# A change to a kernel

A Trainium2 kernel in raw Bass. Each change is traced through the code before it is run; then its result is given, and at the end why.

## The inputs

The reference program's inputs, by name, type and shape:

~~~text
x: float32 [4, 32, 32, 768]
L0_conv_Wqkv: float32 [768, 2304]
L0_conv_Wproj: float32 [768, 768]
L0_conv_bproj: float32 [768]
L0_conv_rel_pos_h: float32 [63, 64]
L0_conv_rel_pos_w: float32 [63, 64]
L1_conv_qkv_w: float32 [768, 2304]
L1_conv_qkv_b: float32 [2304]
L1_conv_proj_w: float32 [768, 768]
L1_conv_proj_b: float32 [768]
L1_conv_rel_pos_h: float32 [95, 64]
L1_conv_rel_pos_w: float32 [95, 64]
~~~

## The kernel

This version passes the check below. Parts that the changes do not touch are left out, as marked.

~~~python
from contextlib import ExitStack
import concourse.bass as bass
from concourse import mybir
F32 = mybir.dt.float32
F32R = mybir.dt.float32r
ALU = mybir.AluOpType
ACT = mybir.ActivationFunctionType
AX_X = mybir.AxisListType.X
P = 128
LAYERS, B, HW, C = 2, 4, 32, 768
S = HW * HW
HEADS, HD = 12, 64
PAIRS = HEADS // 2
CT = C // P
GROUPS = 32
HALF = 512
WC = 256
QKV_CHUNKS, PROJ_CHUNKS = 3 * C // WC, C // WC
CHUNKS = QKV_CHUNKS + PROJ_CHUNKS
SCALE = HD ** -0.5
EPS = 1e-5
STEPS = 8
AHEAD = 2
PROBS = 4
BA, BB, BH, BW = 4, 2, 8, 16
CHANNELS = slice(0, P, 2)
REL_W, REL_H = slice(1, P, 4), slice(3, P, 8)
MAX_ROW = 7
MAX_REL = [slice(1, P, 4), slice(3, P, 4)]
SET = 4
VH, VL = STEPS * (HD + 1), STEPS * HD
VHEAD = VH + VL
REL_BANKS = (0, 1, 2, 3, 6, 7)
ROWS = HW // 2
RECIPS = 2 * 16 * PAIRS
K_PLACE = (2, 2, 0, 1, 3, 2)
V_PLACE = (0, 1, 2, 3, 0, 3)
FIRST_MAX = {(3, 4): (0, 0), (3, 5): (0, 1), (4, 0): (0, 2), (5, 0): (0, 3), (4, 1): (0, 4), (5, 1): (0, 5), (4, 2): (0, 6),
             (5, 2): (0, 7), (5, 3): (1, 0), (4, 4): (1, 1), (4, 5): (1, 2), (5, 4): (1, 3)}
V_ORDER = [(d, k) for d in range(4) for k in range(CT)] + [(d, k) for k in range(4) for d in (4, 5)] + [
    (d, k) for d in (4, 5) for k in (4, 5)]
STAGED = [("q", m) for m in range(CT)] + [("k", 0), ("r", 0), ("r", 1), ("k", 1), ("r", 2), ("k", 2), ("r", 3), ("k", 3),
                                          ("r", 4), ("k", 4), ("r", 5), ("k", 5)]
NSTAGED = len(STAGED)
LATE = 3
ORDER = ["SSMABC"] * LATE + ["SSARBCM", "SSABMC"] + ["SSMABC"] * 3
def two_layers(nc, x, wqkv, wproj, qk_bias, v_bias, proj_bias, by_row, by_col, code_max, code_score, ident, member, member_t,
               result):
    with ExitStack() as ctx:
        def sb(name, shape, dt=F32):
            return ctx.enter_context(nc.sbuf_tensor(name, shape, dt))
        def sem(name):
            return ctx.enter_context(nc.semaphore(name))
        sums_dram = nc.dram_tensor("sums_scratch", (LAYERS * B, HEADS, S), F32, kind="Internal").ap()
        recips_dram = nc.dram_tensor("recips_scratch", (LAYERS * B, HEADS, S), F32, kind="Internal").ap()
        split_dram = {what: nc.dram_tensor(what + "_scratch", (PAIRS, P, 2, S), F32, kind="Internal").ap() for what in "qkr"}
        PART = {"q": (1, 0), "k": (0, 1), "r": (0, 1)}
        col_dram = nc.dram_tensor("col_scratch", (LAYERS, P, HW, P), F32, kind="Internal").ap()
        max_code_dram = nc.dram_tensor("max_code_scratch", (HD, S), F32, kind="Internal").ap()
        score_code_dram = nc.dram_tensor("score_code_scratch", (HD, S), F32, kind="Internal").ap()
        state = nc.dram_tensor("state_scratch", ((LAYERS + 1) * B, C, S), F32, kind="Internal").ap()
        R = sb("R", [P, 27 * S], F32R)
        def rtile(i, count=1):
            return R[:, i * S:(i + count) * S]
# ... lines 65 to 74 left out
        def wsplit(slot, low):
            o = (12 if slot else 15) * S + low * CT * WC
            return R[:, o:o + CT * WC].rearrange("p (k n) -> p k n", k=CT)
# ... lines 78 to 83 left out
        with nc.sbuf_tensor("images", [P, HEADS * VHEAD], F32) as images:
            pass
        V = sb("V", [P, HEADS * VHEAD], F32R)
        v_heads = V[:, :].rearrange("p (h r) -> p h r", h=HEADS)
        xT = images[:, 0:CT * S].rearrange("p (m s) -> p m s", m=CT)
# ... lines 89 to 91 left out
        def v_high(h):
            return V[:, h * VHEAD:h * VHEAD + VH].rearrange("p (t c) -> p t c", c=HD + 1)
        def v_low(h):
            return V[:, h * VHEAD + VH:(h + 1) * VHEAD].rearrange("p (t c) -> p t c", c=HD)
# ... lines 96 to 117 left out
        ps = ctx.enter_context(nc.psum_tensor("ps", [P, 8, HALF], F32))
        def D(i):
            return ps[:, 2 * i:2 * i + 2, :].rearrange("p a n -> p (a n)")
        own = [slice(0, HD), slice(HD, P)]
        consts = sem("consts")
# ... lines 123 to 125 left out
        x_loaded = sem("x_loaded")
        resid_loaded = sem("resid_loaded")
        y_done = sem("y_done")
        copied = sem("copied")
        codes_copied = sem("codes_copied")
        w_loaded = [sem("w_loaded0"), sem("w_loaded1")]
        primed = sem("primed")
        gate = sem("gate")
# ... lines 134 to 159 left out
        score_codes = [sem("score_codes0"), sem("score_codes1")]
# ... lines 161 to 173 left out
        pv_done = sem("pv_done")
# ... lines 175 to 188 left out
        def stage_at(what, m):
            z = STAGED.index((what, m))
            return z, [stage[z % 2][i] for i in PART[what]]
        def stage_free(engine, lb, z):
            engine.wait_ge(stage_stored[z % 2], 16 * (NSTAGED // 2 * lb + z // 2) + 16)
        def bias_out(op, r, on_act):
            at = 2 * (r % ROWS)
            bank = ps[:, REL_BANKS[r % len(REL_BANKS)], 0:2 * CT * HW]
            if r < ROWS:
                a, h = at // BH, at % BH
                out = bias_rows[0:2 * HW, :, :].rearrange("p m (a b n) -> p m a b n", a=BA, b=BB)[:, :, a, :, h * BW:(h + 2) * BW]
                in_ = bank[0:2 * HW].rearrange("p (m b n) -> p m b n", m=CT, b=BB)
            else:
                b, w = at // BW, at % BW
                out = bias_rows[2 * HW:P, :, :].rearrange("p m (a n) -> p (m a) n", a=BA)[:, :, b * BH * BW:(b + 1) * BH * BW]
                out = out.rearrange("p m (h w) -> p m h w", h=BH)[:, :, :, w:w + 2]
                in_ = bank[2 * HW:P].rearrange("p (i m h) -> p m h i", i=2, h=BH)
            return op(out, in_, ACT.Copy) if on_act else op(out, in_)
        @block.sync
        def _(sp):
            for j in range(CT):
                sp.dma_start(first_x[:, j, :], x[0, j * P:(j + 1) * P, :]).then_inc(first_loaded[j], 16)
            def load_chunk(n, layer, j):
                sp.wait_ge(ws_ready, CHUNKS * n + j + 1)
                sp.sem_inc(gate, 1)
                w, c0 = (wqkv, j * WC) if j < QKV_CHUNKS else (wproj, (j - QKV_CHUNKS) * WC)
                src = w[bass.ds(layer, 1), :, c0:c0 + WC].rearrange("a (k p) n -> p (a k) n", p=P)
                sp.dma_start(wraw[:, j % 2, :, :], src).then_inc(w_loaded[j % 2], 16)
            def store_split(lb, what, m):
                z = STAGED.index((what, m))
                sp.wait_ge(lo_staged, NSTAGED * lb + z + 1)
                sp.sem_inc(gate, 1)
                sp.dma_start(split_dram[what][m].rearrange("r l s -> r (l s)"),
                             rtile(23 + 2 * (z % 2), 2).bitcast(F32)).then_inc(stage_stored[z % 2], 16)
            def high_rows(what, p, first, count):
                return split_dram[what][bass.ds(p, 1), first:first + count, PART[what][0], :].rearrange("a r s -> r (a s)")
            def both_rows(what, p, first, count):
                return split_dram[what][bass.ds(p, 1), first:first + count].rearrange("a r l s -> (a r l) s")
            def load_max_ops(e, p):
                sp.dma_start(Qm[e][CHANNELS, :].bitcast(F32), high_rows("q", p, e * HD, HD)).then_inc(max_ops[e], 16)
                for kind in range(2):
                    sp.dma_start(Qm[e][MAX_REL[kind], :].bitcast(F32),
                                 high_rows("r", p, (2 * kind + e) * HW, HW)).then_inc(max_ops[e], 16)
                sp.dma_start(Km[e][CHANNELS, :].bitcast(F32), high_rows("k", p, e * HD, HD)).then_inc(max_ops[e], 16)
            def load_score_ops(e, p):
                sp.dma_start(K1[e][CHANNELS, :].bitcast(F32), high_rows("k", p, e * HD, HD)).then_inc(score_ops[e], 16)
                sp.dma_start(K2[e].bitcast(F32), both_rows("k", p, e * HD, HD)).then_inc(score_ops[e], 16)
                sp.dma_start(Q2[e].bitcast(F32), both_rows("q", p, e * HD, HD)).then_inc(score_ops[e], 16)
            def load_max_codes(e):
                sp.dma_start(Km[e][1:P:2, :].bitcast(F32), max_code_dram).then_inc(max_codes[e], 16)
            def load_score_codes(e):
                sp.dma_start(K1[e][1:P:2, :].bitcast(F32), score_code_dram).then_inc(score_codes[e], 16)
            def load_bias_rows(e, p, a, done):
                first = SET * e + 2 * (a % 2)
                rows = both_rows("r", p, e * HW + a * BH, BH).rearrange("r (a s) -> r a s", a=1)
                sp.dma_start(ring.bitcast(F32)[REL_H, first:first + 2, :], rows.to_broadcast([2 * BH, BB, S])).then_inc(done, 16)
            def load_set(e, p):
                dst = ring.bitcast(F32)[:, SET * e:SET * (e + 1), :]
                src = split_dram["q"][bass.ds(p, 1), e * HD:(e + 1) * HD, PART["q"][0], :].rearrange("a r s -> r a s")
                sp.dma_start(dst[CHANNELS], src.to_broadcast([HD, SET, S])).then_inc(set_loaded[e][0], 16)
                for i in range(2):
                    src = split_dram["r"][bass.ds(p, 1), (2 + e) * HW:(3 + e) * HW].rearrange("a (b r) l s -> (r l) (a b) s", b=BB)
                    sp.dma_start(dst[REL_W, 2 * i:2 * i + 2], src).then_inc(set_loaded[e][i], 16)
                    load_bias_rows(e, p, i, set_loaded[e][i])
            def next_bias_rows(e, p, n, a):
                sp.wait_ge(sc_done, STEPS * n + 2 * a - 2)
                sp.sem_inc(gate, 1)
                load_bias_rows(e, p, a, bias_loaded[e][a - 2])
            def head_rows(dram, lb, h):
                return dram[bass.ds(lb, 1), bass.ds(h, 1), :].rearrange("a h s -> (a h) s")
            def pair_rows(dram, lb, p):
                return dram[bass.ds(lb, 1), bass.ds(2 * p, 2)].rearrange("a h s -> (a h s)").rearrange("(p n) -> p n", p=P)
            def even_sums(lb, p, g):
                sp.wait_ge(out_taken, 4 * g + 4)
                sp.sem_inc(gate, 1)
                sp.dma_start(head_rows(sums_dram, lb, 2 * p),
                             attn[HD:HD + 1, bass.ds(p, 1), :].rearrange("p a s -> p (a s)")).then_inc(sum_stored[0], 16)
            def odd_sums(lb, p, g):
                sp.wait_ge(out_taken, 4 * g + 6)
                sp.sem_inc(gate, 1)
                sp.dma_start(head_rows(sums_dram, lb, 2 * p + 1), odd_out[HD:HD + 1, :]).then_inc(sum_stored[1], 16)
                sp.wait_ge(sum_stored[0], 16 * g + 32)
                sp.sem_inc(gate, 1)
                sp.dma_start(attn[HD:P, bass.ds(p, 1), :].rearrange("p a s -> p (a s)"), odd_out[0:HD, :]).then_inc(out_moved, 16)
            def load_sums(lb, p, g):
                sp.wait_ge(sum_stored[1], 16 * g + 32)
                sp.sem_inc(gate, 1)
                sp.dma_start(rs[:, :], pair_rows(sums_dram, lb, p)).then_inc(rs_loaded, 16)
            def store_recips(lb, p, g):
                sp.wait_ge(rs_ready, g + 1)
                sp.sem_inc(gate, 1)
                sp.dma_start(pair_rows(recips_dram, lb, p), rs[:, :]).then_inc(rs_stored, 16)
            def load_recips(lb, p, g):
                sp.wait_ge(rs_stored, 16 * g + 16)
                sp.sem_inc(gate, 1)
                sp.wait_ge(an_ready, g + 1)
                sp.sem_inc(gate, 1)
                for e in range(2):
                    sp.dma_start(recip[own[e], :], head_rows(recips_dram, lb, 2 * p + e).to_broadcast([HD, S])).then_inc(recip_loaded, 16)
            def pair(lb, p, first=False, max_ahead=True, last=False):
                g = PAIRS * lb + p
                n = 2 * g
                next_bias_rows(0, p, n, 2)
                if first:
                    sp.wait_ge(v_dead, CT * (lb + 1))
                    sp.sem_inc(gate, 1)
                    load_score_codes(1)
                load_score_ops(1, p)
                if not first:
                    odd_sums(lb, p - 1, g - 1)
                next_bias_rows(0, p, n, 3)
                if not first:
                    load_sums(lb, p - 1, g - 1)
                if not last:
                    sp.wait_ge(max_done, STEPS * (n + 2))
                    sp.sem_inc(gate, 1)
                    load_max_ops(1, p + 1)
                else:
                    sp.wait_ge(pv_done, STEPS * (HEADS * lb + 6) + PROBS)
                    sp.sem_inc(gate, 1)
                    sp.wait_ge(copied, 16 * (lb + 2))
                    sp.sem_inc(gate, 1)
                    sp.dma_start(xT[:, :, :], state[bass.ds(lb + 1, 1)].rearrange("a (m p) s -> p (a m) s", p=P)).then_inc(x_loaded, 16)
                if not first:
                    store_recips(lb, p - 1, g - 1)
                    load_recips(lb, p - 1, g - 1)
                if not last:
                    sp.wait_ge(sc_done, STEPS * (n + 1))
                    sp.sem_inc(gate, 1)
                    load_set(0, p + 1)
                next_bias_rows(1, p, n + 1, 2)
                if not last:
                    load_score_ops(0, p + 1)
                even_sums(lb, p, g)
                next_bias_rows(1, p, n + 1, 3)
                if max_ahead:
                    sp.wait_ge(max_done, STEPS * (n + 3))
                    sp.sem_inc(gate, 1)
                    load_max_ops(0, p + 2)
                if not last:
                    sp.wait_ge(sc_done, STEPS * (n + 2))
                    sp.sem_inc(gate, 1)
                    load_set(1, p + 1)
                else:
                    load_chunk(lb, lb // B, QKV_CHUNKS + 2)
            load_chunk(0, 0, 0)
            for dst, src in ((memb, member), (membt, member_t), (idt, ident)):
                sp.dma_start(dst[tuple([slice(None)] * len(dst.shape))], src).then_inc(consts, 16)
            load_chunk(0, 0, 1)
            sp.wait_ge(xs_ready, CT)
            sp.sem_inc(gate, 1)
            sp.dma_start(col_dram, by_col).then_inc(codes_copied, 16)
            sp.dma_start(max_code_dram, code_max).then_inc(codes_copied, 16)
            sp.dma_start(score_code_dram, code_score).then_inc(codes_copied, 16)
            sp.dma_start(state[0:1], x[0:1]).then_inc(copied, 16)
            sp.wait_ge(codes_copied, 48)
            sp.sem_inc(gate, 1)
            with sp.Fori(0, LAYERS * B) as lb:
                layer = lb // B
                sp.dma_start(qkb[:, :], qk_bias[bass.ds(layer, 1)].rearrange("a p m -> p (a m)")).then_inc(small, 16)
                sp.dma_start(vb[:, :], v_bias[bass.ds(layer, 1)].rearrange("a p m -> p (a m)")).then_inc(small, 16)
                sp.dma_start(projb[:, :], proj_bias[bass.ds(layer, 1)].rearrange("a p m -> p (a m)")).then_inc(small, 16)
                load_chunk(lb, layer, 2)
                sp.dma_start(row_table, by_row[bass.ds(layer, 1)].rearrange("a p r n -> p (a r) n")).then_inc(tables, 16)
                sp.dma_start(col_table, col_dram[bass.ds(layer, 1)].rearrange("a p r n -> p (a r) n")).then_inc(tables, 16)
                load_chunk(lb, layer, 3)
                for m in range(CT):
                    store_split(lb, "q", m)
                    if m % 2:
                        load_chunk(lb, layer, m // 2 + 4)
                store_split(lb, "k", 0)
                store_split(lb, "r", 0)
                store_split(lb, "r", 1)
                load_max_codes(0)
                load_score_codes(0)
                sp.wait_ge(stage_stored[0], 16 * (NSTAGED // 2 * lb + 4) + 16)
                sp.sem_inc(gate, 1)
                sp.wait_ge(stage_stored[1], 16 * (NSTAGED // 2 * lb + 4) + 16)
                sp.sem_inc(gate, 1)
                load_max_ops(0, 0)
                load_score_ops(0, 0)
                store_split(lb, "k", 1)
                load_chunk(lb, layer, 7)
                for m in range(2, CT):
                    store_split(lb, "r", m)
                    store_split(lb, "k", m)
                    if m == 3:
                        load_chunk(lb, layer, 8)
                load_chunk(lb, layer, 9)
                ahead = (lb + 1) % B
                sp.dma_start(state[bass.ds(ahead, 1)], x[bass.ds(ahead, 1)]).then_inc(copied, 16)
                sp.wait_ge(v_done, (CT - 1) * lb + 4)
                sp.sem_inc(gate, 1)
                load_max_codes(1)
                load_max_ops(1, 0)
                load_chunk(lb, layer, 10)
                sp.wait_ge(v_dead, CT * lb + 2)
                sp.sem_inc(gate, 1)
                load_set(0, 0)
                sp.wait_ge(max_done, STEPS * (HEADS * lb + 1))
                sp.sem_inc(gate, 1)
                load_max_ops(0, 1)
                for i in range(2):
                    sp.wait_ge(stage_stored[i], 16 * NSTAGED // 2 * (lb + 1) + 16)
                    sp.sem_inc(gate, 1)
                sp.wait_ge(v_dead, CT * lb + 4)
                sp.sem_inc(gate, 1)
                load_set(1, 0)
                pair(lb, 0, first=True)
                with sp.Fori(0, PAIRS - 3) as i:
                    pair(lb, i + 1)
                pair(lb, PAIRS - 2, max_ahead=False)
                pair(lb, PAIRS - 1, max_ahead=False, last=True)
                g = PAIRS * (lb + 1)
                odd_sums(lb, PAIRS - 1, g - 1)
                load_sums(lb, PAIRS - 1, g - 1)
                store_recips(lb, PAIRS - 1, g - 1)
                load_recips(lb, PAIRS - 1, g - 1)
                sp.wait_ge(pv_done, STEPS * HEADS * (lb + 1) + PROBS)
                sp.sem_inc(gate, 1)
                sp.dma_start(resid, state[bass.ds(lb, 1)].rearrange("a (m p) s -> p (a m) s", p=P)).then_inc(resid_loaded, 16)
                following = (lb + 1) % (LAYERS * B) // B
                load_chunk(lb + 1, following, 0)
                load_chunk(lb + 1, following, 1)
                for m in range(CT):
                    sp.wait_ge(y_evac, CT * (lb + 1) + m + 1)
                    sp.sem_inc(gate, 1)
                    for dst in (state[bass.ds(lb + B, 1), m * P:(m + 1) * P, :], result[bass.ds(lb, 1), m * P:(m + 1) * P, :]):
                        sp.dma_start(dst.rearrange("a p s -> p (a s)"), resid[:, m, :]).then_inc(stored, 16)
            sp.wait_ge(stored, 32 * CT * LAYERS * B + 16)
            sp.sem_inc(gate, 1)
        @block.tensor
        def _(pe):
            def three(out, a, b, first, last):
                pe.matmul(out, a[0], b[0], start=first, stop=False)
                pe.matmul(out, a[0], b[1], start=False, stop=False)
                return pe.matmul(out, a[1], b[0], start=False, stop=last)
            def weights_step(slot, m, k, dst):
                cols = slice(m * P, (m + 1) * P)
                for half in range(2):
                    toks = slice(half * HALF, (half + 1) * HALF)
                    last = three(dst[:, toks], (wsplit(slot, 0)[:, k, cols], wsplit(slot, 1)[:, k, cols]),
                                 (xh[k][:, toks], xl[k][:, toks]), k == 0, k == CT - 1)
                return last
            def token_group(slot, half, k, dst):
                for i in range(4):
                    toks = slice((4 * half + i) * P, (4 * half + i + 1) * P)
                    last = three(dst[:, i * WC:(i + 1) * WC], (xh[k][:, toks], xl[k][:, toks]),
                                 (wsplit(slot, 0)[:, k, :], wsplit(slot, 1)[:, k, :]),
                                 k == 0 and i % 2 == 0, k == CT - 1 and i % 2 == 1)
                return last
            def max_tile(e, g, n, j, spare=False, start=False):
                if j == 0:
                    pe.wait_ge(max_ops[e], 64 * (g + 1))
                if not (start and j < 2):
                    pe.wait_ge(max_taken, STEPS * n + j - (1 if spare else 0))
                if j == 0 and not start:
                    pe.wait_ge(row_ready, n)
                dst = D(1) if spare and j % 2 else D(2)
                for half in range(2):
                    ks = slice(half * HALF, (half + 1) * HALF)
                    last = pe.matmul(dst[:, ks], Qm[e][:, j * P:(j + 1) * P], Km[e][:, ks], start=True, stop=True)
                last.then_inc(max_done, 1)
            def max_row(n):
                pe.wait_ge(max_spread, n + 1)
                pe.matmul(ps[0:SET * STEPS, 4, 0:P], nmax_all[:, :, :].rearrange("p v t -> p (v t)"), idt[:, :],
                          start=True, stop=True).then_inc(row_done, 1)
            def scores(e, g, n, u, s, part, guarded=True):
                if part == 0:
                    if u == 0:
                        pe.wait_ge(score_ops[e], 48 * (g + 1))
                        pe.wait_ge(row_loaded[e], 16 * (g + 1 + e))
                    if u in (0, 2):
                        pe.wait_ge(set_loaded[e][u // 2], (48 - 8 * u) * (g + 1))
                    if u in (4, 6):
                        pe.wait_ge(bias_loaded[e][u // 2 - 2], 16 * (g + 1))
                    if guarded:
                        pe.wait_ge(probs_ready, 2 * s - 2)
                ks = slice(u * P, (u + 1) * P)
                for half in range(2):
                    qs = slice(half * HALF, (half + 1) * HALF)
                    out = D(u % 2)[:, qs]
                    if part == 0:
                        pe.matmul(out, K1[e][:, ks], ring[:, SET * e + u % 4, qs], start=True, stop=False)
                    else:
                        last = pe.matmul(out, K2[e][:, ks], Q2[e][:, qs], start=False, stop=True)
                if part == 1:
                    last.then_inc(sc_done, 1)
            def values(h, n, u, s, part):
                vh, vl = v_high(h), v_low(h)
                if part < 2:
                    if part == 0:
                        pe.wait_ge(probs_ready, 2 * (s + 1))
                    if u == 0:
                        pe.wait_ge(out_taken, 2 * n + part + 1)
                    qs = slice(part * HALF, (part + 1) * HALF)
                    pe.matmul(ps[0:HD + 1, 6 + part, :], vh[:, u, :], Ph[u % PROBS][:, qs], start=(u == 0), stop=False)
                    pe.matmul(ps[0:HD, 6 + part, :], vl[:, u, :], Ph[u % PROBS][:, qs], start=False, stop=False)
                else:
                    pe.wait_ge(lo_ready, s + 3)
                    for half in range(2):
                        qs = slice(half * HALF, (half + 1) * HALF)
                        last = pe.matmul(ps[0:HD + 1, 6 + half, :], vh[:, u, :], Pl[u % PROBS][:, qs], start=False, stop=(u == STEPS - 1))
                    last.then_inc(pv_done, 1)
            def pair(lb, p, last_pair):
                g = PAIRS * lb + p
                for t in range(2 * STEPS):
                    e, u = t // STEPS, t % STEPS
                    n, s = 2 * g + e, 2 * STEPS * g + t
                    f = (t + AHEAD) // STEPS
                    part = 0
                    for what in ORDER[u]:
                        if what in "ABC":
                            values(2 * p + e, n, u, s, "ABC".index(what))
                        elif what == "S":
                            if not (last_pair and f == 2):
                                scores(f % 2, g + f // 2, 2 * g + f, (t + AHEAD) % STEPS, s + AHEAD, part)
                                part += 1
                        elif what == "R":
                            if not (last_pair and e == 1):
                                max_row(n + 1)
                        else:
                            h = e + (1 if u < LATE else 2)
                            if not (last_pair and h > 1):
                                max_tile(h % 2, g + h // 2, 2 * g + h, (u - LATE) % STEPS)
            def group_sums(n, value):
                if value == 0:
                    pe.wait_ge(aggr_ready, CT * (n + 1))
                else:
                    pe.wait_ge(norm_dve, 7 * n + 5)
                for c in range(CT):
                    moving = cvar[:, c:c + 1] if value else mv[:, c, 0:1]
                    last = pe.matmul(ps[0:GROUPS, 6, value:value + 1], memb[:, c, :], moving, start=(c == 0), stop=(c == CT - 1))
                last.then_inc(norm_pe, 1)
            def group_spread(n, value):
                if value == 0:
                    pe.wait_ge(norm_dve, 7 * n + 1)
                else:
                    pe.wait_ge(norm_pool, n + 1)
                for c in range(CT):
                    last = pe.matmul(ps[:, 7, CT * value + c:CT * value + c + 1], membt[:, c, :], gstat[:, 2 * value:2 * value + 1], start=True, stop=True)
                last.then_inc(norm_pe, 1)
            pe.wait_ge(consts, 48)
            for value in range(2):
                group_sums(0, value)
                group_spread(0, value)
            with pe.Fori(0, LAYERS * B) as lb:
                def qk_tile(m, dst):
                    if m % 2 == 0:
                        pe.wait_ge(ws_ready, CHUNKS * lb + m // 2 + 3)
                    for k in range(CT):
                        if m == 0:
                            pe.wait_ge(xs_ready, CT * lb + k + 1)
                        last = weights_step(m // 2 % 2, m % 2, k, dst)
                    last.then_inc(mt_done, 1)
                def bias_free(r):
                    pe.wait_ge(rel_dve if r % 2 else rel_act, ROWS * lb + r // 2 + 1)
                def bias_tile(r):
                    bank = ps[:, REL_BANKS[r % len(REL_BANKS)], 0:2 * CT * HW]
                    for i in range(2):
                        at = 2 * (r % ROWS) + i
                        if r < ROWS:
                            moving = qT.rearrange("p m (a b h w) -> p m a b h w", a=BA, b=BB, h=BH)[:, :, at // BH, :, at % BH, :]
                            out = bank[0:2 * HW].rearrange("p (m b i w) -> p m b i w", m=CT, b=BB, i=2)[:, :, :, i, :]
                            table = row_table[:, at, :]
                        else:
                            moving = qTw.rearrange("p m (w h) -> p m w h", w=HW)[:, :, at, :]
                            out = bank[:, i * CT * HW:(i + 1) * CT * HW].rearrange("p (m h) -> p m h", m=CT)
# ... lines 557 to 583 left out
                qk_tile(CT + 5, D(K_PLACE[5]))
                n0 = HEADS * lb
                for d, k in V_ORDER:
                    j = CT + d // 2
                    if d % 2 == 0 and k == 0:
                        pe.wait_ge(ws_ready, CHUNKS * lb + j + 3)
                    if k == 0 and d < 4:
                        pe.wait_ge(lo_staged, NSTAGED * lb + STAGED.index(("k", (2, 3, 5, 4)[d])) + 1)
                    elif k == 0:
                        pe.wait_ge(v_evac, CT * lb + (1 if d == 4 else 4))
                    last = token_group(j % 2, d % 2, k, D(V_PLACE[d]))
                    if d == CT - 1:
                        last.then_inc(v_dead, 1)
                    elif k == CT - 1:
                        last.then_inc(v_done, 1)
                    if (d, k) in FIRST_MAX:
                        h, tile = FIRST_MAX[d, k]
                        if (h, tile) == (0, 0):
                            pe.wait_ge(max_codes[0], 16 * (lb + 1))
                            pe.wait_ge(v_evac, CT * lb + 3)
                        if (h, tile) == (1, 0):
                            pe.wait_ge(max_codes[1], 16 * (lb + 1))
                        max_tile(h, PAIRS * lb, n0 + h, tile, spare=True, start=(h == 0))
                    if (d, k) == (4, 3):
                        max_row(n0)
                pe.wait_ge(v_evac, CT * lb + 5)
                pe.wait_ge(score_codes[0], 16 * (lb + 1))
                for u in range(AHEAD):
                    if u == 1:
                        pe.wait_ge(max_taken, STEPS * (n0 + 1) + 4)
                    for part in range(2):
                        scores(0, PAIRS * lb, n0, u, None, part, guarded=False)
                max_tile(1, PAIRS * lb, n0 + 1, 4)
                pe.wait_ge(v_evac, CT * (lb + 1))
                pe.wait_ge(ones_ready, lb + 1)
                pe.wait_ge(score_codes[1], 16 * (lb + 1))
                pe.sem_inc(gate, 1)
                for p in range(PAIRS):
                    pair(lb, p, p == PAIRS - 1)
                pe.wait_ge(probs_ready, 2 * STEPS * HEADS * (lb + 1))
                def y_step(m, k):
                    last = weights_step((m // 2 + 1) % 2, m % 2, k, D(m % 3))
                    if m == CT - 1:
                        last.then_inc(y_dead, 1)
                    elif k == CT - 1:
                        last.then_inc(y_done, 1)
                for m in range(3):
                    if m % 2 == 0:
                        pe.wait_ge(ws_ready, CHUNKS * lb + QKV_CHUNKS + m // 2 + 3)
                    for k in range(CT - 1):
                        if m == 0:
                            pe.wait_ge(al_ready, CT * lb + k + 1)
                        if m == 2:
                            if k == 0:
                                pe.wait_ge(out_taken, 2 * HEADS * (lb + 1) + 2)
                            if k < 4:
                                (group_sums, group_spread)[k % 2](lb + 1, k // 2)
                        y_step(m, k)
                pe.wait_ge(al_ready, CT * (lb + 1))
                for m in range(3):
                    y_step(m, CT - 1)
                for m in range(3, CT):
                    if m % 2 == 0:
                        pe.wait_ge(ws_ready, CHUNKS * lb + QKV_CHUNKS + m // 2 + 3)
                    pe.wait_ge(y_evac, CT * (lb + 1) + m - 2)
                    for k in range(CT):
                        y_step(m, k)
        @block.scalar
        def _(act):
            def copy(out, in_):
                return act.activation(out, in_, ACT.Copy)
            def w_high(n, j):
                act.wait_ge(w_loaded[j % 2], 16 * (CHUNKS // 2 * n + j // 2 + 1))
                copy(wsplit(j % 2, 0), wraw[:, j % 2, :, :]).then_inc(wh_ready, 1)
            def exps(u, s):
                act.wait_ge(sc_done, s + 1)
                act.wait_ge(lo_ready, s + 1)
                act.activation(p32[:, u % 2, :], D(u % 2), ACT.Exp, scale=SCALE).then_inc(probs_ready, 1)
                act.wait_ge(pv_done, s + 1)
                act.activation(Ph[u % PROBS], D(u % 2), ACT.Exp, scale=SCALE).then_inc(probs_ready, 1)
            def load_row(e, n):
                act.wait_ge(row_ready, n + 1)
                act.dma_start(R[MAX_ROW:MAX_ROW + 1, SET * e * S:SET * (e + 1) * S].bitcast(F32),
                              rowf[:, :].bitcast(F32)).then_inc(row_loaded[e], 16)
            def out_half(e, p, g, half):
                cols = slice(half * HALF, (half + 1) * HALF)
                if e == 0:
                    dst = attn[0:HD + 1, bass.ds(p, 1), cols].rearrange("p a s -> p (a s)")
                else:
                    dst = odd_out[0:HD + 1, cols]
                    if half == 0:
                        act.wait_ge(sum_stored[1], 16 * g + 16)
                        act.wait_ge(out_moved, 16 * g + 16)
                copy(dst, ps[0:HD + 1, 6 + half, :]).then_inc(out_taken, 1)
            def attn_high(c):
                act.activation(xh[c], attn[:, c, :], ACT.Identity, bias=vb[:, c:c + 1]).then_inc(ah_ready, 1)
            def x_high(n, k, xT=xT):
                act.wait_ge(xn_ready, CT * n + k + 1)
                copy(xh[k], xT[:, k, :]).then_inc(xh_ready, 1)
            def key_high(lb, m):
                z, tiles = stage_at("k", m)
                stage_free(act, lb, z)
                act.wait_ge(mt_done, 2 * CT * lb + CT + m + 1)
                act.activation(tiles[0], D(K_PLACE[m]), ACT.Identity, bias=qkb[:, CT + m:CT + m + 1]).then_inc(hi_staged, 1)
            def bias_high(lb, m):
                z, tiles = stage_at("r", m)
                stage_free(act, lb, z)
                copy(tiles[0], bias_rows[:, m, :]).then_inc(hi_staged, 1)
            def value_high(lb, d):
                if d < CT - 1:
                    act.wait_ge(v_done, (CT - 1) * lb + d + 1)
                else:
                    act.wait_ge(v_dead, CT * (lb + 1))
                t0, h0 = d % 2 * 4, d // 2 * 4
                for_tiles = v_heads[:, h0:h0 + 4, 0:VH].rearrange("p h (t c) -> p t h c", c=HD + 1)[:, t0:t0 + 4, :, 0:HD]
                copy(for_tiles, D(V_PLACE[d]).rearrange("p (t h c) -> p t h c", t=4, h=4)).then_inc(vh_ready, 1)
            def pair(lb, p, last_pair):
                g = PAIRS * lb + p
                for t in range(2 * STEPS):
                    e, u = t // STEPS, t % STEPS
                    s = 2 * STEPS * g + t
                    if not (last_pair and t + AHEAD >= 2 * STEPS):
                        exps((t + AHEAD) % STEPS, s + AHEAD)
                    if u == LATE and not (last_pair and e == 1):
                        load_row(1 - e, 2 * g + e + 1)
                    if u == STEPS - 1:
                        act.wait_ge(pv_done, s + 1 + PROBS)
                        for half in range(2):
                            out_half(e, p, g, half)
                    if last_pair and t == 5:
                        act.wait_ge(max_done, STEPS * HEADS * (lb + 1))
                        w_high(lb, QKV_CHUNKS)
                    if last_pair and t in (8, 10, 12, 14):
                        c = t // 2 - 4
                        act.wait_ge(sc_done, 2 * STEPS * g + STEPS + (0, 0, 6, 8)[c])
                        act.wait_ge(an_ready, PAIRS * lb + c + 2)
                        attn_high(c)
                    if last_pair and t == 14:
                        act.wait_ge(sc_done, 2 * STEPS * (g + 1))
                        w_high(lb, QKV_CHUNKS + 1)
            w_high(0, 0)
            for k in range(CT):
                x_high(0, k, first_x)
            with act.Fori(0, LAYERS * B) as lb:
                act.wait_ge(y_dead, CT * lb + 1)
                w_high(lb, 1)
# ... lines 730 to 763 left out
                pair(lb, PAIRS - 1, True)
                act.wait_ge(pv_done, STEPS * HEADS * (lb + 1) + PROBS)
                act.wait_ge(an_ready, PAIRS * (lb + 1))
                attn_high(4)
# ... lines 768 to 777 left out
        def _(dve):
            for ring_sem, free in ((ws_ready, 2), (lo_ready, 2), (pv_done, PROBS), (out_taken, 2), (y_dead, 1), (y_evac, CT),
                                   (stored, 16), (sum_stored[0], 16), (sum_stored[1], 16), (out_moved, 16), (an_ready, 1),
                                   (stage_stored[0], 16), (stage_stored[1], 16), (row_loaded[1], 16)):
                dve.sem_inc(ring_sem, free)
            def max_take(e, n, j, spare=False):
                dve.wait_ge(max_done, STEPS * n + j + 1)
                dve.tensor_reduce(nmax[:, e, j:j + 1], D(1) if spare and j % 2 else D(2), AX_X, ALU.max, negate=True).then_inc(max_taken, 1)
            def max_all(e, n):
                dve.wait_ge(max_taken, STEPS * (n + 1))
                dve.tensor_copy(nmax_all[:, :, :], nmax[:, e:e + 1, :].to_broadcast([P, SET, STEPS])).then_inc(max_spread, 1)
            def row(e, g, n):
                dve.wait_ge(row_done, n + 1)
                dve.wait_ge(row_loaded[1 - e], 16 * (g + 1))
                dve.tensor_copy(rowf[:, :], ps[0:SET * STEPS, 4, 0:P]).then_inc(row_ready, 1)
            def low(u, s):
                dve.wait_ge(probs_ready, 2 * (s + 1))
                dve.wait_ge(pv_done, s + 1)
                dve.tensor_tensor(Pl[u % PROBS], p32[:, u % 2, :], Ph[u % PROBS], ALU.subtract).then_inc(lo_ready, 1)
            def normalise_pair(lb, p):
                g = PAIRS * lb + p
                dve.wait_ge(recip_loaded, 32 * (g + 1))
                dve.wait_ge(out_moved, 16 * (g + 1) + 16)
                tile = attn[:, bass.ds(p, 1), :].rearrange("p a s -> p (a s)")
                dve.tensor_tensor(tile, tile, recip[:, :], ALU.mult).then_inc(an_ready, 1)
            def attn_low(lb, c):
                dve.wait_ge(ah_ready, CT * lb + c + 1)
                dve.scalar_tensor_tensor(xl[c], attn[:, c, :], vb[:, c:c + 1], xh[c], ALU.add, ALU.subtract).then_inc(al_ready, 1)
            def recips(g):
                dve.wait_ge(rs_loaded, 16 * (g + 1))
                dve.reciprocal(rs[:, :], rs[:, :]).then_inc(rs_ready, 1)
            def pair(lb, p, last_pair, first_pair=False):
                g = PAIRS * lb + p
                for t in range(2 * STEPS):
                    e, u = t // STEPS, t % STEPS
                    n, s = 2 * g + e, 2 * STEPS * g + t
                    if u == LATE and not (last_pair and e == 1):
                        row(1 - e, g + e, n + 1)
                    h = e + (1 if u < LATE else 2)
                    if not (last_pair and h > 1):
                        max_take(h % 2, 2 * g + h, (u - LATE) % STEPS)
                        if u == LATE - 1:
                            max_all(h % 2, 2 * g + h)
                    if not (last_pair and t + AHEAD >= 2 * STEPS):
                        low((t + AHEAD) % STEPS, s + AHEAD)
                    if t == 3 and not first_pair:
                        recips(g - 1)
                    if t == 12 and not first_pair:
                        normalise_pair(lb, p - 1)
                    if last_pair and t in (8, 10, 12, 14):
                        attn_low(lb, t // 2 - 4)
            def x_stats(n, c, xT=xT):
                for half in range(2):
                    dve.bn_stats(stats[:, c, 6 * half:6 * half + 6], xT[:, c, half * HALF:(half + 1) * HALF]).then_inc(stat_ready, 1)
            def x_aggregate(n):
                dve.wait_ge(stat_ready, 2 * CT * (n + 1))
                dve.sem_inc(gate, 1)
                for c in range(CT):
                    dve.bn_aggr(mv[:, c, :], stats[:, c, :]).then_inc(aggr_ready, 1)
            def means_in(n):
                dve.wait_ge(norm_pe, 4 * n + 1)
                dve.tensor_copy(gstat[:, 0:1], ps[0:GROUPS, 6, 0:1]).then_inc(norm_dve, 1)
            def deviations(n):
                dve.wait_ge(norm_pe, 4 * n + 2)
                dve.tensor_copy(cmean[:, :], ps[:, 7, 0:CT]).then_inc(norm_dve, 1)
                dve.wait_ge(norm_dve, 7 * n + 2)
                dve.tensor_tensor(dev[:, :], mv[:, :, 0], cmean[:, :], ALU.subtract).then_inc(norm_dve, 1)
                dve.wait_ge(norm_dve, 7 * n + 3)
                dve.tensor_tensor(dev2[:, :], dev[:, :], dev[:, :], ALU.mult).then_inc(norm_dve, 1)
                dve.wait_ge(norm_dve, 7 * n + 4)
                dve.tensor_tensor(cvar[:, :], dev2[:, :], mv[:, :, 1], ALU.add).then_inc(norm_dve, 1)
            def variances_in(n):
                dve.wait_ge(norm_pe, 4 * n + 3)
                dve.tensor_scalar(gstat[:, 1:2], ps[0:GROUPS, 6, 1:2], EPS, None, ALU.add).then_inc(norm_dve, 1)
            def spread_in(n):
                dve.wait_ge(norm_pe, 4 * n + 4)
                dve.tensor_copy(crstd[:, :], ps[:, 7, CT:2 * CT]).then_inc(norm_dve, 1)
            def x_norm(n, c, xT=xT):
                if c == 0:
                    dve.wait_ge(norm_dve, 7 * (n + 1))
                dve.tensor_scalar(xT[:, c, :], xT[:, c, :], cmean[:, c:c + 1], crstd[:, c:c + 1],
                                  ALU.subtract, ALU.mult).then_inc(xn_ready, 1)
            def x_low(n, k, xT=xT):
                dve.wait_ge(xh_ready, CT * n + k + 1)
                dve.tensor_tensor(xl[k], xT[:, k, :], xh[k], ALU.subtract).then_inc(xs_ready, 1)
            def y_out(lb, m):
                if m < CT - 1:
                    dve.wait_ge(y_done, (CT - 1) * lb + m + 1)
                else:
                    dve.wait_ge(y_dead, CT * (lb + 1) + 1)
                dve.scalar_tensor_tensor(resid[:, m, :], D(m % 3), projb[:, m:m + 1], resid[:, m, :],
                                         ALU.add, ALU.add).then_inc(y_evac, 1)
            def query_split(lb, m):
                z, tiles = stage_at("q", m)
                dve.wait_ge(mt_evac, CT * lb + m + 1)
                if m == 0:
                    dve.wait_ge(stored, 32 * CT * lb + 16)
                stage_free(dve, lb, z)
                dve.tensor_copy(tiles[0], qT[:, m, :]).then_inc(qh_staged, 1)
                dve.wait_ge(qh_staged, CT * lb + m + 1)
                dve.tensor_tensor(tiles[1], qT[:, m, :], tiles[0], ALU.subtract).then_inc(lo_staged, 1)
                for b in range(BB):
                    src = qT[:, m, :].rearrange("p (a b n) -> p a b n", a=BA, b=BB)[:, :, b, :].rearrange("p a (h w) -> p a h w", h=BH)
                    dst = qTw[:, m, b * BW * HW:(b + 1) * BW * HW].rearrange("p (w a h) -> p a h w", a=BA, h=BH)
                    dve.tensor_copy(dst, src).then_inc(qw_ready, 1)
            def key_low(lb, m):
                z, tiles = stage_at("k", m)
                dve.wait_ge(hi_staged, 2 * CT * lb + z - CT + 1)
                dve.scalar_tensor_tensor(tiles[1], D(K_PLACE[m]), qkb[:, CT + m:CT + m + 1], tiles[0],
                                         ALU.add, ALU.subtract).then_inc(lo_staged, 1)
            def bias_low(lb, m):
                z, tiles = stage_at("r", m)
                dve.wait_ge(hi_staged, 2 * CT * lb + z - CT + 1)
                dve.tensor_tensor(tiles[1], bias_rows[:, m, :], tiles[0], ALU.subtract).then_inc(lo_staged, 1)
            def value_low(lb, d):
                dve.wait_ge(vh_ready, CT * lb + d + 1)
                t0, h0 = d % 2 * 4, d // 2 * 4
                high = v_heads[:, h0:h0 + 4, 0:VH].rearrange("p h (t c) -> p t h c", c=HD + 1)[:, t0:t0 + 4, :, 0:HD]
                dst = v_heads[:, h0:h0 + 4, VH:VHEAD].rearrange("p h (t c) -> p t h c", c=HD)[:, t0:t0 + 4]
                dve.tensor_tensor(dst, D(V_PLACE[d]).rearrange("p (t h c) -> p t h c", t=4, h=4), high,
                                  ALU.subtract).then_inc(v_evac, 1)
            dve.wait_ge(consts, 48)
            for c in range(CT):
                dve.wait_ge(first_loaded[c], 16)
                x_stats(0, c, first_x)
            x_aggregate(0)
            means_in(0)
            deviations(0)
            variances_in(0)
            spread_in(0)
            for c in range(CT):
                x_norm(0, c, first_x)
            for k in range(CT):
                x_low(0, k, first_x)
            with dve.Fori(0, LAYERS * B) as lb:
                dve.wait_ge(small, 48 * (lb + 1))
                for m in range(CT):
                    query_split(lb, m)
                key_low(lb, 0)
                for r in range(1, HW, 2):
                    dve.wait_ge(rel_done, HW * lb + r + 1)
                    bias_out(dve.tensor_copy, r, False).then_inc(rel_dve, 1)
                bias_low(lb, 0)
                bias_low(lb, 1)
                key_low(lb, 1)
                for m in range(2, CT):
                    bias_low(lb, m)
                    key_low(lb, m)
                n0 = HEADS * lb
                for d in range(3):
                    value_low(lb, d)
# ... lines 929 to 940 left out
                max_take(1, n0 + 1, 4)
                low(0, STEPS * HEADS * lb)
                low(1, STEPS * HEADS * lb + 1)
                pair(lb, 0, False, first_pair=True)
                with dve.Fori(0, PAIRS - 2) as i:
# ... lines 946 to 948 left out
                attn_low(lb, 4)
                dve.wait_ge(x_loaded, 16 * n)
                x_stats(n, 0)
                recips(PAIRS * lb + PAIRS - 1)
# ... lines 953 to 972 left out
        def _(pool):
            pool.memset(gstat[:, 3:4], -0.5).then_inc(primed, 1)
            pool.wait_ge(primed, 1)
            def w_low(lb, j):
                pool.wait_ge(wh_ready, CHUNKS * lb + j + 1)
                pool.tensor_tensor(wsplit(j % 2, 1), wraw[:, j % 2, :, :], wsplit(j % 2, 0), ALU.subtract).then_inc(ws_ready, 1)
            def inverse_deviation(n):
                pool.wait_ge(norm_dve, 7 * n + 6)
                pool.tensor_tensor(gstat[:, 2:3], gstat[:, 1:2], gstat[:, 3:4], ALU.pow).then_inc(norm_pool, 1)
                pool.wait_ge(norm_pool, n + 1)
                pool.sem_inc(gate, 1)
            w_low(0, 0)
            inverse_deviation(0)
            with pool.Fori(0, LAYERS * B) as lb:
                for j in range(1, 7):
                    w_low(lb, j)
                pool.wait_ge(rel_done, HW * (lb + 1))
                pool.wait_ge(lo_staged, NSTAGED * lb + CT)
                pool.sem_inc(gate, 1)
                ones = v_heads[:, :, 0:VH].bitcast(F32).rearrange("p h (t c) -> p h t c", c=HD + 1)[:, :, :, HD:HD + 1]
                pool.memset(ones.rearrange("p h t c -> p h (t c)"), 1.0).then_inc(ones_ready, 1)
                for j in range(7, QKV_CHUNKS + 2):
                    w_low(lb, j)
                inverse_deviation(lb + 1)
                for j in range(QKV_CHUNKS + 2, CHUNKS):
                    w_low(lb, j)
                w_low(lb + 1, 0)
def kernel(x, L0_conv_Wqkv, L0_conv_Wproj, L0_conv_bproj, L0_conv_rel_pos_h, L0_conv_rel_pos_w,
# ... lines 1001 to 1004 left out
    def f(a):
        return np.asarray(a)
    at = np.arange(HW)
    window = at[:, None] - at[None, :] + HW - 1
    by_row = np.zeros((LAYERS, P, HW, 2 * HW), np.float32)
    by_col = np.zeros((LAYERS, P, HW, P), np.float32)
    for l, (rh, rw) in enumerate(((L0_conv_rel_pos_h, L0_conv_rel_pos_w), (L1_conv_rel_pos_h, L1_conv_rel_pos_w))):
        for e in range(2):
# ... lines 1013 to 1043 left out
    ins = [nc.dram_tensor(f"in_{k}", a.shape, mybir.dt.from_np(a.dtype), kind="ExternalInput").ap() for k, a in arrays.items()]
    out = nc.dram_tensor("result", (LAYERS * B, C, S), F32, kind="ExternalOutput").ap()
# ... lines 1046 to 1050 left out
~~~

## The check

Each version is built for the chip and then run in the instruction-level simulator with its race detector on. The run must end, and the outputs must be finite and agree with the reference within bounds. A version can fail by a data race, a semaphore race, a deadlock, NaN or inf, wrong values, a read of memory that it has not written, or a refusal by the build. The simulator fills memory that was never written with NaN and refuses most reads of bytes that still belong to an earlier tile.

## Change 1, to the kernel above

~~~diff
--- before.py
+++ after.py
@@ -303,12 +303,6 @@
                     sp.wait_ge(max_done, STEPS * (n + 2))
                     sp.sem_inc(gate, 1)
                     load_max_ops(1, p + 1)
-                else:
-                    sp.wait_ge(pv_done, STEPS * (HEADS * lb + 6) + PROBS)
-                    sp.sem_inc(gate, 1)
-                    sp.wait_ge(copied, 16 * (lb + 2))
-                    sp.sem_inc(gate, 1)
-                    sp.dma_start(xT[:, :, :], state[bass.ds(lb + 1, 1)].rearrange("a (m p) s -> p (a m) s", p=P)).then_inc(x_loaded, 16)
                 if not first:
                     store_recips(lb, p - 1, g - 1)
                     load_recips(lb, p - 1, g - 1)
@@ -330,11 +324,17 @@
                     sp.sem_inc(gate, 1)
                     load_set(1, p + 1)
                 else:
+                    sp.wait_ge(pv_done, STEPS * (HEADS * lb + 6) + PROBS)
+                    sp.sem_inc(gate, 1)
+                    sp.wait_ge(copied, 16 * (lb + 2))
+                    sp.sem_inc(gate, 1)
+                    sp.dma_start(xT[:, :, :], state[bass.ds(lb + 1, 1)].rearrange("a (m p) s -> p (a m) s", p=P)).then_inc(x_loaded, 16)
                     load_chunk(lb, lb // B, QKV_CHUNKS + 2)
             load_chunk(0, 0, 0)
             for dst, src in ((memb, member), (membt, member_t), (idt, ident)):
                 sp.dma_start(dst[tuple([slice(None)] * len(dst.shape))], src).then_inc(consts, 16)
             load_chunk(0, 0, 1)
+            load_chunk(0, 0, 2)
             sp.wait_ge(xs_ready, CT)
             sp.sem_inc(gate, 1)
             sp.dma_start(col_dram, by_col).then_inc(codes_copied, 16)
@@ -348,7 +348,6 @@
                 sp.dma_start(qkb[:, :], qk_bias[bass.ds(layer, 1)].rearrange("a p m -> p (a m)")).then_inc(small, 16)
                 sp.dma_start(vb[:, :], v_bias[bass.ds(layer, 1)].rearrange("a p m -> p (a m)")).then_inc(small, 16)
                 sp.dma_start(projb[:, :], proj_bias[bass.ds(layer, 1)].rearrange("a p m -> p (a m)")).then_inc(small, 16)
-                load_chunk(lb, layer, 2)
                 sp.dma_start(row_table, by_row[bass.ds(layer, 1)].rearrange("a p r n -> p (a r) n")).then_inc(tables, 16)
                 sp.dma_start(col_table, col_dram[bass.ds(layer, 1)].rearrange("a p r n -> p (a r) n")).then_inc(tables, 16)
                 load_chunk(lb, layer, 3)
@@ -415,7 +414,10 @@
                     sp.sem_inc(gate, 1)
                     for dst in (state[bass.ds(lb + B, 1), m * P:(m + 1) * P, :], result[bass.ds(lb, 1), m * P:(m + 1) * P, :]):
                         sp.dma_start(dst.rearrange("a p s -> p (a s)"), resid[:, m, :]).then_inc(stored, 16)
+                load_chunk(lb + 1, following, 2)
             sp.wait_ge(stored, 32 * CT * LAYERS * B + 16)
+            sp.sem_inc(gate, 1)
+            sp.wait_ge(w_loaded[0], 16 * (CHUNKS // 2 * LAYERS * B + 2))
             sp.sem_inc(gate, 1)
         @block.tensor
         def _(pe):
@@ -502,6 +504,8 @@
                             values(2 * p + e, n, u, s, "ABC".index(what))
                         elif what == "S":
                             if not (last_pair and f == 2):
+                                if p == 0 and t + AHEAD == STEPS and part == 0:
+                                    pe.wait_ge(score_codes[1], 16 * (lb + 1))
                                 scores(f % 2, g + f // 2, 2 * g + f, (t + AHEAD) % STEPS, s + AHEAD, part)
                                 part += 1
                         elif what == "R":
@@ -616,7 +620,6 @@
                 max_tile(1, PAIRS * lb, n0 + 1, 4)
                 pe.wait_ge(v_evac, CT * (lb + 1))
                 pe.wait_ge(ones_ready, lb + 1)
-                pe.wait_ge(score_codes[1], 16 * (lb + 1))
                 pe.sem_inc(gate, 1)
                 for p in range(PAIRS):
                     pair(lb, p, p == PAIRS - 1)
@@ -896,7 +899,6 @@
                 dst = v_heads[:, h0:h0 + 4, VH:VHEAD].rearrange("p h (t c) -> p t h c", c=HD)[:, t0:t0 + 4]
                 dve.tensor_tensor(dst, D(V_PLACE[d]).rearrange("p (t h c) -> p t h c", t=4, h=4), high,
                                   ALU.subtract).then_inc(v_evac, 1)
-            dve.wait_ge(consts, 48)
             for c in range(CT):
                 dve.wait_ge(first_loaded[c], 16)
                 x_stats(0, c, first_x)
~~~

### Trace

1. Hunks in order.
 - Sync `pair`, last pair: the `xT` load, with its `pv_done` and `copied` waits, leaves the middle.
 - The same block reappears at the end of the last pair, before `load_chunk(..., QKV_CHUNKS + 2)`.
 - Prologue: `load_chunk(0, 0, 2)` added (`wraw` slot 0, `w_loaded[0]`).
 - Loop head: `load_chunk(lb, layer, 2)` removed.
 - Loop tail: `load_chunk(lb + 1, following, 2)` added, with a final `w_loaded[0]` wait.
 - PE: the `score_codes[1]` wait moves from before the pairs to p=0, t=6.
 - DVE: `wait_ge(consts, 48)` removed.

2. `xT` move: is the overwritten V dead? `xT` covers 6*1024 = 6144 words of `images`, which shares its space with V. `VHEAD` = 520+512 = 1032, so heads 0 to 5 are covered (6192 words). The wait `STEPS * (HEADS * lb + 6) + PROBS` travels with the load and proves those heads read.

3. Can the later load deadlock? DVE waits `x_loaded` after its last pair. Sync first needs `store_recips` and `load_recips` (`rs_ready` and `an_ready` from DVE's pair code), `even_sums` (`out_taken` from ACT's even head) and `next_bias_rows(1,...)` with `sc_done` at 8(n+1)+4. All of these come from within this pair or the one before, and DVE's pair does not wait on `x_loaded`. `odd_sums` and `load_sums` for the last pair still follow the `xT` load, as before. No cycle.

4. `copied` reaches 16(lb+2) through one prologue copy and lb+1 loop copies, all issued earlier on sync. The source `state[lb+1]` is unchanged.

5. Prologue chunk 2: `ws_ready` must reach 3. DVE primes 2, and `w_low(0, 0)` gives 3. That needs `wh_ready` 1, from ACT's `w_high(0,0)`, which waits only for chunk 0. No xs-dependent step is needed, so no hang. Slot 0 of `wraw` has been read by both `w_high` and `w_low` by then.

6. Loop tail: `load_chunk(lb+1, following, 2)` waits `ws_ready >= 12(lb+1)+3`, met by the pool's closing `w_low(lb + 1, 0)`. At lb=0 this is 15 = 2+1+12. At lb=7 it is 99, and the total is 2+1+96 = 99. Its ACT half, `w_high(lb+1,0)`, lies in lines left out; the old loop head needed the same event without any newer sync DMA except the three bias loads. Those feed `small`, which DVE waits for in the next iteration. The layer is right: `following` is (lb+1)//4, or 0 at the end.

7. Is `w_loaded[0]` ambiguous? Chunk 2 is issued only after `w_low(n,0)`, thus after ACT's wait for chunk 0 has passed. The last count is 6*8+2 = 50 increments of 16, equal to `16 * (CHUNKS // 2 * LAYERS * B + 2)`. The extra final DMA is waited for.

8. Do the table loads lose an order? Before, they followed the chunk 2 wait on sync. They still do, as that wait now lies earlier in the same stream.

9. `score_codes[1]`: its first need is K1[1]. In `pair`, f = (t+2)//8 becomes 1 at t=6, part 0; all earlier scores use K1[0]. The new wait at `t + AHEAD == STEPS` and p == 0 stands ahead of that matmul. `ORDER[6]` begins "SS", so part 0 comes first. Later pairs keep the odd code rows, since `load_score_ops` writes only `CHANNELS`. The next image's codes require `v_dead` of that image, later in PE order.

10. What else did the old wait order? It implied that sync had passed both final `stage_stored` waits before scores 2 and 3. Stage tiles are `rtile(23..26)`; `Pl` or `Ph` may share them. Scores 4 and up still imply this through `bias_loaded`, issued after those waits. For u=2 and 3 only `set_loaded[0][1]` is waited, issued before them. Could `Pl[2]` overwrite a tile still being stored? The places of `Ph` and `Pl`, and DVE and ACT lines just before the pairs, are left out. Probabilities 0 and 1 were already produced from prologue scores without the old wait, so any such sharing by their own tiles must be guarded in those unseen lines. Whether that guard names both stage semaphores is not shown; this remains open.

11. `consts` on DVE: it covered `memb`, `membt`, `idt`. Those are read by PE alone in the printed lines, behind `pe.wait_ge(consts, 48)`. DVE's statistics read `first_x` behind `first_loaded`. Closed.

12. Weighing: counts, slots and codes close. The riskiest new access is K1[1] at t=6, closed by the moved `pe.wait_ge(score_codes[1], ...)`. The residual doubt is a data race on stage tiles in step 10, which no printed line establishes. The forecast is a pass.

Verdict before the run: it passes the check (chance of passing: 77 in 100).

### Result

The version passed the check. It also gave the right result on a Trainium2 chip.

## Why change 1 passed

A near version failed with a semaphore race:

~~~text
SemaphoreRace: The program ends on core 0 but no engine of the core is ordered after these semaphore increments. Wait for each on core 0 before the program ends (a plain Pool drain also waits for Pool's own DMAs):
  semaphore $114 w_loaded0: SP (I-1029) (incremented it to 800)
~~~

From that version to this one:

~~~diff
--- before.py
+++ after.py
@@ -417,4 +417,6 @@
                 load_chunk(lb + 1, following, 2)
             sp.wait_ge(stored, 32 * CT * LAYERS * B + 16)
+            sp.sem_inc(gate, 1)
+            sp.wait_ge(w_loaded[0], 16 * (CHUNKS // 2 * LAYERS * B + 2))
             sp.sem_inc(gate, 1)
         @block.tensor
~~~

The easiest place to break was the end of the program. `load_chunk(lb + 1, following, 2)` now runs at the tail of every image. For images 0 to 6 the next image uses the chunk, but after image 7 there is no next image to consume it. `w_loaded[0]` therefore gets one more trailing increment beyond chunk 0's: 6 even chunks for each of 8 images, plus chunks 0 and 2, make 50, and 50 * 16 = 800.

The near version lacks only the final wait and its gate increment. Its message names `w_loaded0`, "incremented it to 800", by SP I-1029, and that number matches this last load. The rule comes from the message: an engine of the core must be ordered after each such increment before the program ends. `sp.wait_ge(w_loaded[0], 16 * (CHUNKS // 2 * LAYERS * B + 2))` waits for exactly 800.

The earlier kernel loaded chunk 2 at the loop head, where the same image uses it, so it had no such tail.

The other moves keep their order in the printed code. The `xT` load takes its `pv_done` and `copied` waits with it. The `score_codes[1]` wait still precedes the first use of `K1[1]`, at t=6.

The trace in hindsight. Step 7 decided it: it counted 50 increments of 16 and saw that the extra final DMA is waited for, which is the wait that the near version lacks. The closing step ranked `K1[1]` as riskiest instead, and step 9 closes that.

Step 10 has false words: "For u=2 and 3 only `set_loaded[0][1]` is waited". These scores run in `pair` with `guarded=True`, so each also waits `probs_ready` at 2s-2, which is 2 and 4 for the first image.

Its doubt about stage tiles rests on left-out lines. The run reported no race there, but the guarding line remains unseen. Step 6 also left ACT's `w_high(lb+1,0)` to unseen lines; the run ended, so no deadlock arose there.

To carry over. When a load for the next iteration is moved to the tail of a loop, count its semaphore through the last iteration, where nothing consumes it, and check that an engine of the core is ordered after that last increment before the program ends.
